# A change to a kernel

A Trainium2 kernel in raw Bass. Each change is traced through the code before it is run; then its result is given, and at the end why.

## The inputs

From the reference program:

~~~python
kernel_name = 'mk_flamingo_gated_d2_seqx_r8_5a418d'
~~~

The reference program's inputs, by name, type and shape:

~~~text
x: float32 [64, 64, 128]
ctx_1024: float32 [64, 64, 128]
mask_BxSxS2_ik1: int32 [64, 64, 64]
g_xattn: float32 [2]
g_ffn: float32 [2]
L0_xattn_w_q: float32 [128, 128]
L0_xattn_b_q: float32 [128]
L0_xattn_w_k: float32 [128, 128]
L0_xattn_b_k: float32 [128]
L0_xattn_w_v: float32 [128, 128]
L0_xattn_b_v: float32 [128]
L0_xattn_w_o: float32 [128, 128]
L0_xattn_b_o: float32 [128]
L0_ffn_Wg: float32 [8, 128]
L0_ffn_W1: float32 [8, 128, 512]
L0_ffn_b1: float32 [8, 512]
L0_ffn_W2: float32 [8, 512, 128]
L0_ffn_b2: float32 [8, 128]
L1_xattn_in_proj_weight: float32 [128, 384]
L1_xattn_in_proj_bias: float32 [384]
L1_xattn_out_proj_weight: float32 [128, 128]
L1_xattn_out_proj_bias: float32 [128]
L1_ffn_w_router: float32 [128, 16]
L1_ffn_w_fc: float32 [16, 128, 64]
L1_ffn_w_gate: float32 [16, 128, 64]
L1_ffn_w_proj: float32 [16, 64, 128]
~~~

## The kernel

This version passes the check below. Parts that the changes do not touch are left out, as marked.

~~~python
from contextlib import ExitStack
import concourse.bass as bass
from concourse import mybir
F32 = mybir.dt.float32
BF16 = mybir.dt.bfloat16
I32 = mybir.dt.int32
U32 = mybir.dt.uint32
ALU = mybir.AluOpType
ACT = mybir.ActivationFunctionType
X = mybir.AxisListType.X
B, S, D = 64, 64, 128
H, DK = 16, 8
HP = H // 2
VW = 2 + 2 * DK
P = 128
NT = B * S // P
E0, HID0 = 8, 512
NC0 = HID0 // P
# ... lines 19 to 24 stand in the diff
EPS = 1e-5
SCALE = DK ** -0.5
# ... lines 27 to 30 left out
        self.t, self.par, self.half = t, par, half
def number(t):
    return Tile(t, t % 2, t // 2)
def pipeline(eng, steps, count):
    most = max(skew for _, skew in steps)
    least = min(0, min(skew for _, skew in steps))
    first = most + 2 + most % 2
    last = count + least
    last -= (last - first) % 2
    def alone(n):
        for step, skew in steps:
# ... lines 42 to 52 left out
def wait(eng, sem, value):
    if not (isinstance(value, int) and value <= 0):
        eng.wait_ge(sem, value)
def apart(eng):
    eng.nop(nofuse=True)
class Chain:
    def __init__(self, eng, sem, t, n):
        self.eng, self.sem, self.base, self.n, self.k = eng, sem, t * n, n, 0
# ... lines 61 to 67 left out
Q = 4
NQ = NT // Q
def run(steps):
    first = min(skew for _, _, skew in steps)
    last = max(skew for _, _, skew in steps)
    for n in range(first, NT + last):
        for step, every, skew in steps:
            if (n - skew) % every == 0 and 0 <= n - skew < NT:
                step((n - skew) // every)
def attention(nc, layer, x_all, w, dram, r, hook, sems):
    with ExitStack() as ctx:
        def sb(name, shape, dt=F32):
            return ctx.enter_context(nc.sbuf_tensor(f"{name}_{layer}", shape, dt))
        def ps(name, shape, dt=F32):
            return ctx.enter_context(nc.psum_tensor(f"{name}_{layer}", shape, dt))
        def sem(name):
            if name not in sems:
                sems[name] = nc.alloc_semaphore(name=name)
# ... lines 86 to 92 stand in the diff
        mask_all = sb("mask_all", [P, Q])
        mask_value = sb("mask_value", [P, Q])
        mask_bias = sb("mask_bias", [P, 2, Q, S], BF16)
# ... lines 96 to 99 left out
        xn = sb("xn", [P, Q, D])
# ... lines 101 to 111 left out
        maxes = sb("maxes", [P, 2, H])
        r_stats = sb("r_stats", [P, 6])
# ... lines 114 to 120 stand in the diff
        X_ps = ps("X_ps", [P, Q, P])
        L_ps = X_ps[:, :, :].rearrange("p u c -> p (u c)")
# ... lines 123 to 128 left out
        Y_ps = ps("Y_ps", [P, Q, P])
        x_in = [sem("x_in0"), sem("x_in1")]
# ... lines 131 to 135 left out
        ln_stats = sem("ln_stats")
# ... lines 137 to 150 left out
        zeroed = sem("zeroed")
# ... lines 152 to 163 left out
        y_added = sem("y_added")
# ... lines 165 to 173 left out
        if masked:
# ... lines 175 to 177 left out
            first = sb("r_first", [P, Q])
# ... lines 179 to 181 left out
            row = sb("r_row", [P, RING], I32)
            choose_chain = sem("choose_chain")
            chosen_ready = sem("chosen_ready")
            ranked = sem("ranked")
            rows_chain = sem("rows_chain")
# ... lines 187 to 219 stand in the diff
                for s in range(2):
                    half = slice(s * S, (s + 1) * S)
                    nc.gpsimd.memset(v_blk[half, :, :, :, :, s:s + 1], 1.0).then_inc(zeroed, 1)
                pool.wait_ge(zeroed, 3)
            def norm(q):
                pool.wait_ge(ln_stats, Q * (q + 1))
                wait(pool, xn_ready, Q * (q - 1))
                nc.gpsimd.tensor_tensor(mv[:, q % 2, :, 1], mv[:, q % 2, :, 1], w["eps"][:, :], ALU.add).then_inc(ln_rstd, 1)
# ... lines 228 to 246 left out
            def r_norm(q):
                pool.wait_ge(r_stats_ready, Q * (q + 1))
                wait(pool, r_xn_ready, Q * (q - 1))
                nc.gpsimd.tensor_tensor(r_mv[:, q % 2, :, 1], r_mv[:, q % 2, :, 1], w["eps"][:, :], ALU.add).then_inc(r_rstd_ready, 1)
                pool.wait_ge(r_rstd_ready, 3 * q + 1)
                nc.gpsimd.tensor_scalar(r_mv[:, q % 2, :, 0], r_mv[:, q % 2, :, 0], -1.0, None, ALU.mult).then_inc(r_rstd_ready, 1)
                nc.gpsimd.tensor_tensor(r_rstd[:, q % 2, :], r_mv[:, q % 2, :, 1], w["minus_half"][:, :], ALU.pow).then_inc(r_rstd_ready, 1)
                pool.wait_ge(r_rstd_ready, 3 * q + 3)
# ... lines 255 to 260 stand in the diff
                                        r_xn[:, t % RING, :], None).then_inc(scattered[t % 4], 16)
            steps = [(norm, Q, -8), (r_norm, Q, 12), (blocks, 1, -2), (add_bias, Q, -4)]
            if masked:
                clear()
                run(steps + [(scatter, 1, 20)])
# ... lines 266 to 277 stand in the diff
                q, u = t // Q, t % Q
# ... lines 279 to 299 left out
                def step(q):
                    act.wait_ge(v_made, 2 * q + h + 1)
                    act.wait_ge(zeroed, 3)
                    wait(act, av_made, Q * (q - 2) + 2 * h + 2)
                    for s in range(2):
                        half = slice(s * S, (s + 1) * S)
                        last = nc.scalar.copy(v_blk[half, q % 2, 2 * h:2 * h + 2, :, :, 2 + s * DK:2 + (s + 1) * DK].rearrange("p u b j d -> p (u b j) d"),
                                              V_ps[half, 2 * h:2 * h + 2, :, :, :].rearrange("p u b j d -> p (u b j) d"))
                    last.then_inc(v_ready, 1)
                return step
            def exp(g):
                def step(t):
                    act.wait_ge(probs_turned, 2 * t + g + 1)
                    wait(act, av_made, t - 1)
                    nc.scalar.activation(probT[:, t % 2, 4 * g:4 * g + 4, :], T_ps[g][:, :, :], ACT.Exp, scale=SCALE).then_inc(probT_ready, 1)
                return step
            def avT_out(q):
                act.wait_ge(av_turned, 2 * q + 2)
                wait(act, y_made, q)
                nc.scalar.copy(avT[:, :, :], Y_ps[:, :, :]).then_inc(avT_ready, 1)
            def r_normed(t):
                q, u = t // Q, t % Q
# ... lines 322 to 328 stand in the diff
                act.wait_ge(r_turned, q + 1)
                wait(act, logits_made, q)
                nc.scalar.copy(r_xnT[:, :, :], X_ps[:, :, :]).then_inc(r_xnT_ready, 1)
            def keep_logits(q):
                act.wait_ge(logits_made, q + 1)
                nc.scalar.copy(r["logits"][:, q * Q:(q + 1) * Q, :], LOG).then_inc(logits_read, 1)
            steps = [(xnT_out, Q, -4), (r_xnT_out, Q, 17), (ctxT_out, Q, -5), (avT_out, Q, 6), (v_out(0), Q, -1), (v_out(1), Q, 0)]
# ... lines 336 to 339 left out
        def _(dve):
            def maximum(g):
                def step(t):
                    heads = slice(g * HP, (g + 1) * HP)
                    dve.wait_ge(scored, t + 1)
                    nc.vector.tensor_reduce(maxes[:, t % 2, heads], S_ps[g][:, :, :], X, ALU.max).then_inc(max_ready, 1)
                return step
            def subtract(g):
                def step(t):
                    heads = slice(g * HP, (g + 1) * HP)
                    dve.wait_ge(max_ready, 2 * t + g + 1)
                    wait(dve, probs_turned, 2 * (t - 2) + g + 1)
                    nc.vector.tensor_tensor(
                        prob[:, t % 2, heads, :], S_ps[g][:, :, :],
                        maxes[:, t % 2, heads].unsqueeze(2).to_broadcast([P, HP, S]), ALU.subtract).then_inc(shifted, 1)
                return step
            def divide(p):
# ... lines 357 to 361 left out
                nc.vector.tensor_tensor(av[:, 2 * h:2 * h + 2, :].rearrange("p u (j r d) -> p (u j) r d", j=HP, r=2),
                                        AV[:, :, 2:].rearrange("p m (r d) -> p m r d", r=2),
                                        rden[:, :, :].unsqueeze(3).to_broadcast([P, 2 * HP, 2, DK]),
                                        ALU.mult).then_inc(divided, 1)
            def add(q):
                xq = x_all[:, q * Q * D:(q + 1) * Q * D].rearrange("p (u d) -> p u d", u=Q)
                dve.wait_ge(y_made, q + 1)
# ... lines 369 to 378 stand in the diff
                dve.wait_ge(bn_done, t + 1)
                wait(dve, ln_ready, t // Q - 1)
                nc.vector.bn_aggr(mv[:, t // Q % 2, t % Q, :], stats[:, :]).then_inc(ln_stats, 1)
            def r_stat(t):
                dve.wait_ge(y_added, t // Q + 1)
                wait(dve, r_stats_ready, t)
                nc.vector.bn_stats(r_stats[:, :], x_all[:, t * D:(t + 1) * D]).then_inc(r_bn_done, 1)
# ... lines 386 to 410 left out
            def rows(q):
# ... lines 412 to 415 left out
                nc.vector.tensor_tensor(r["start"][:, :], r["start"][:, :], RANK[:, Q, :], ALU.add).then_inc(counted, 1)
                step(nc.vector.tensor_tensor(picked[:, :, :], place[:, :, :], chosen[:, :, :], ALU.mult))
                step(nc.vector.tensor_reduce(r["row_all"][:, q * Q:(q + 1) * Q], picked[:, :, :], X, ALU.add))
                for k in range(Q):
                    if q * Q + k >= RING:
                        dve.wait_ge(scattered[k], 16 * ((q * Q - RING) // 4 + 1))
                nc.vector.tensor_copy(row[:, at:at + Q], r["row_all"][:, q * Q:(q + 1) * Q]).then_inc(rows_ready, 1)
# ... lines 423 to 428 stand in the diff
        def _(pe):
            ident = w["ident"]
# ... lines 431 to 445 left out
            def turn_r(q):
                pe.wait_ge(r_xn_ready, Q * (q + 1))
                pe.wait_ge(xnT_ready, min(q + 6, NQ))
                if masked:
# ... lines 450 to 456 stand in the diff
                pe.wait_ge(r_xnT_ready, q + 1)
# ... lines 458 to 460 left out
            def rank(q):
                pe.wait_ge(chosen_ready, q + 1)
                pe.wait_ge(ctxT_ready, min(q + 7, NQ))
                nc.tensor.matmul(RANK[:, 0:Q, :], r["before"][:, :], chosen[:, :, :], start=True, stop=False, skip_group_check=True)
# ... lines 465 to 472 left out
                nc.tensor.matmul(Q_ps[:, :, :], w["wq"][:, :], xnT[:, :, :], start=True, stop=True).then_inc(q_made, 1)
# ... lines 474 to 476 left out
                nc.tensor.matmul(Q_ps[:, :, :], w["wk"][:, :], ctxT[:, q % 2, :, :], start=True, stop=True).then_inc(k_made, 1)
# ... lines 478 to 508 left out
                def step(t):
                    pe.wait_ge(shifted, 2 * t + g + 1)
                    wait(pe, probT_ready, 2 * (t - 1) + g + 1)
                    for j in range(4):
                        pair = prob[:, t % 2, 8 * g + 2 * j:8 * g + 2 * j + 2, :].rearrange("p r k -> p (r k)")
                        last = nc.tensor.transpose(T_ps[g][:, j, :], pair, ident[:, :])
                    last.then_inc(probs_turned, 1)
# ... lines 516 to 535 left out
                    last = nc.tensor.matmul(Y_ps[:, u, :], avT[:, u, :], w["wo"][:, :], start=True, stop=True)
# ... lines 537 to 542 left out
def assign1(nc, r, tg):
    with ExitStack() as ctx:
        def sb(name, shape, dt=F32):
            return ctx.enter_context(nc.sbuf_tensor("a1_" + name, shape, dt))
        def sem(name):
            return ctx.enter_context(nc.semaphore("a1_" + name))
        ALL = [P, NT, E1]
# ... lines 550 to 552 left out
        first = sb("first", [P, 2, NT])
# ... lines 554 to 569 left out
        chain = sem("chain")
# ... lines 571 to 577 left out
        moved = sem("moved")
        moved_out = sem("moved_out")
        block = ctx.enter_context(nc.Block())
        vec = nc.vector
# ... lines 582 to 608 left out
            step(vec.tensor_tensor(r["sent"][:, :, :], over[:, :, :], r["slot"][:, :, :], ALU.add))
# ... lines 610 to 625 left out
        def _(pool):
            def stage(T):
                wait(pool, moved, T.t - 1)
                nc.gpsimd.tensor_copy(xn_now[:, T.par, :], r["xn"][:, bass.ds(T.t * D, D)]).then_inc(staged, 1)
            pipeline(pool, [(stage, 0)], NT)
        @block.scalar
        def _(act):
            act.wait_ge(shift_ready, 2)
            nc.scalar.activation(shifted[:, :, :], shifted[:, :, :], ACT.Exp).then_inc(exp_done, 1)
            nc.scalar.activation(gap[:, :], gap[:, :], ACT.Exp).then_inc(exp_done, 1)
            def out(T):
                act.wait_ge(moved, T.t + 1)
                nc.scalar.copy(r["slotsT"][:, :, bass.ds(T.t * 2, 2), :].rearrange("p e b s -> p b e s"),
                               X_ps[T.par][:, 0:2 * SLOTS].rearrange("p (b e s) -> p b e s", b=2, e=E1)).then_inc(moved_out, 1)
            pipeline(act, [(out, 0)], NT)
        @block.tensor
        def _(pe):
            for k in range(2):
                pe.wait_ge(chosen_ready, k + 1)
                last = nc.tensor.matmul(R_ps[k][:, :, :], r["before"][:, :], chosen_bf[:, k, :, :], start=True, stop=k == 0)
# ... lines 646 to 648 left out
            def move(T):
# ... lines 650 to 652 left out
                nc.tensor.matmul(X_ps[T.par][:, 0:2 * SLOTS], xn_now[:, T.par, :], dispatch[:, T.par, :], start=True,
# ... lines 654 to 659 stand in the diff
        def ps(name, shape, dt=F32):
# ... lines 661 to 712 stand in the diff
                                   r["edges"][:, :].unsqueeze(1).to_broadcast([P, E0, NT]), ALU.is_gt))
            step(vec.tensor_reduce(tiles[:, :], over[:, :, :], X, ALU.add))
# ... lines 715 to 826 stand in the diff
        def sb(name, shape, dt=F32):
            return ctx.enter_context(nc.sbuf_tensor("f1_" + name, shape, dt))
        def sem(name):
            return ctx.enter_context(nc.semaphore("f1_" + name))
        gate, fc, proj, weights_in = (r["f1"][n] for n in ("gate", "fc", "proj", "in"))
        silu = sb("silu", [P, 2, N])
        hid = sb("hid", [P, 2, N])
# ... lines 834 to 836 left out
        up = sem("up")
        silu_done = sem("silu_done")
        hid_ready = sem("hid_ready")
        down = sem("down")
# ... lines 841 to 844 left out
        def _(dve):
            for q in range(PAIRS):
                dve.wait_ge(silu_done, q + 1)
                wait(dve, down, 2 * (q - 1))
                nc.vector.tensor_tensor(hid[:, q % 2, :], F_ps[q % 2][:, :], silu[:, q % 2, :], ALU.mult).then_inc(hid_ready, 1)
# ... lines 850 to 880 left out
def collect(nc, r, x_all, outT, out):
    with ExitStack() as ctx:
        def sb(name, shape, dt=F32):
            return ctx.enter_context(nc.sbuf_tensor("c_" + name, shape, dt))
        def sem(name):
            return ctx.enter_context(nc.semaphore("c_" + name))
# ... lines 887 to 894 left out
        T_ps = [ctx.enter_context(nc.psum_tensor(f"c_T_ps{n}", [P, 512], F32)) for n in range(2)]
        Y_ps = [ctx.enter_context(nc.psum_tensor(f"c_Y_ps{n}", [P, 512], F32)) for n in range(2)]
        staged = sem("staged")
        turned = sem("turned")
        turned_out = sem("turned_out")
        y_ready = sem("y_ready")
        y_out = sem("y_out")
        stored = [sem("stored0"), sem("stored1")]
        block = ctx.enter_context(nc.Block())
        @block.gpsimd
        def _(pool):
            def stage(T):
                wait(pool, turned, T.t - 1)
                nc.gpsimd.tensor_copy(slots_now[:, T.par, :], outT[:, bass.ds(2 * T.t, 2), :, :].rearrange("p b e s -> p (b e s)")).then_inc(staged, 1)
            pipeline(pool, [(stage, 0)], NT)
        @block.scalar
        def _(act):
            def turn_out(T):
                act.wait_ge(turned, T.t + 1)
                wait(act, y_ready, T.t - 1)
                nc.scalar.copy(slots[:, T.par, :, :].rearrange("p b k -> p (b k)"), T_ps[T.par][:, 0:256])
                nc.scalar.copy(combine_now[:, T.par, :, :].rearrange("p b k -> p (b k)"), T_ps[T.par][:, 256:512]).then_inc(turned_out, 1)
            pipeline(act, [(turn_out, 0)], NT)
# ... lines 918 to 955 left out
        def _(sp):
            def store(T):
                sp.wait_ge(y_out, T.t + 1)
                sp.dma_start(out[bass.ds(T.t * P, P), :], final[:, T.par, :]).then_inc(stored[T.par], 16)
            pipeline(sp, [(store, 0)], NT)
            for s in stored:
                sp.wait_ge(s, 16 * NT // 2)
def setup(nc, d, tg, w0, w1, columns, rows):
    with ExitStack() as own:
        def sem(name):
            return own.enter_context(nc.semaphore(name))
# ... lines 967 to 971 left out
        rows_in = sem("rows_in")
        loaded = sem("weights_in")
        tanh_done = sem("tanh_done")
        block = own.enter_context(nc.Block())
        @block.sync
# ... lines 977 to 982 stand in the diff
                nc.gpsimd.memset(what[:, :, :], 0.0)
        @block.scalar
        def _(act):
            act.dma_start(columns[0][:, :], d["columns0"]).then_inc(loaded, 16)
            act.wait_ge(rows_in, 16)
            nc.scalar.activation(tg[:, :], w0["gates"][:, :], ACT.Tanh).then_inc(tanh_done, 1)
        @block.tensor
        def _(pe):
            for n, w in enumerate((w0, w1)):
                pe.wait_ge(bv_laid, n + 1)
                nc.tensor.matmul(B_ps[n][:, 0:D], bv_rows[:, n, :], w["wo"][:, :], start=True,
                                 stop=True).then_inc(bv_wo, 1)
        @block.vector
        def _(dve):
# ... lines 997 to 1003 stand in the diff
            for n, w in enumerate((w0, w1)):
                dve.wait_ge(bv_wo, n + 1)
                nc.vector.tensor_tensor(w["bo"][:, :], w["bo"][:, :], B_ps[n][:, 0:D], ALU.add).then_inc(bo_added, 1)
                dve.wait_ge(bo_added, n + 1)
                nc.vector.tensor_scalar(w["wo"][:, :], w["wo"][:, :], tg[:, n:n + 1], None, ALU.mult)
# ... lines 1009 to 1020 stand in the diff
    out, at = {}, 0
# ... lines 1022 to 1025 left out
def program(nc, d, out):
    with ExitStack() as ctx:
        def sb(name, shape, dt=F32):
            return ctx.enter_context(nc.sbuf_tensor(name, shape, dt))
        x_all = sb("x_all", [P, NT * D])
        tg = sb("tg", [P, 4])
        rows = sb("row_constants", [P, width(IN_ROWS)])
        columns = [sb(f"columns{n}", [P, width(IN_COLUMNS[n])]) for n in range(2)]
        w0 = cut(columns[0], IN_COLUMNS[0])
        w0.update(cut(rows, IN_ROWS))
        w1 = dict(w0)
        w1.update(cut(columns[1], IN_COLUMNS[1]))
        w0.update(bo=w0["bo0"], minus_half=sb("minus_half", [P, Q]), eps=sb("eps", [P, Q]), ident_bf=sb("ident_bf", [P, P], BF16))
# ... lines 1039 to 1048 stand in the diff
        d["casts"] = [(w0["ident_bf"][:, :], w0["ident"][:, :]), (r0["before0_bf"][:, :], r0["before0"][:, :]),
                      (r0["before1_bf"][:, :], r0["before1"][:, :]), (r0["ones1_bf"][:, :], r0["ones1"][:, :])]
        d["ones_bf"] = r0["ones_bf"]
        f1 = r1["f1"] = {"in": ctx.enter_context(nc.semaphore("f1_weights_in"))}
# ... lines 1053 to 1066 stand in the diff
                if t < E0:
                    what = f0["w2"][:, t, :, :]
                elif t < E0 + 2:
# ... lines 1070 to 1078 stand in the diff
        r1["logits"] = sb("logits1", [P, NT, E1])
        with ExitStack() as own:
            r1["slotsT"] = own.enter_context(nc.sbuf_tensor("slotsT", [P, E1, B, CAP], F32))
            experts = [(f1["gate"][:, :, :], d["w_gate"].rearrange("e d h -> d e h"), f1["in"]),
# ... lines 1083 to 1085 left out
            with ExitStack() as kept:
                r1["xn"] = kept.enter_context(nc.sbuf_tensor("xn_all", [P, NT * D], F32))
                attention(nc, 1, x_all, w1, d, r1, {"experts": experts, "act": []}, sems)
# ... lines 1089 to 1092 left out
def kernel(**inputs):
# ... lines 1094 to 1099 left out
    T = B * S
    arrays = {
        "x": i["x"].reshape(T, D), "ctx": i["ctx_1024"].reshape(T, D), "mask": i["mask_BxSxS2_ik1"].reshape(T, S),
    }
# ... lines 1104 to 1108 left out
    bias = i["L1_xattn_in_proj_bias"]
    parts[0].update(bq=i["L0_xattn_b_q"], bk=i["L0_xattn_b_k"], bv=i["L0_xattn_b_v"])
    parts[1].update(bq=bias[:D], bk=bias[D:2 * D], bv=bias[2 * D:])
    parts[2].update(bo0=i["L0_xattn_b_o"], bo1=i["L1_xattn_out_proj_bias"])
    columns, rows = parts[0], parts[2]
# ... lines 1114 to 1119 stand in the diff
    columns["before1"] = ((row < col) & same).astype(np.float32)
    columns["ones1"] = same.astype(np.float32)
    columns["batch_slot"] = (row // S * SLOTS + E1 * CAP).astype(np.float32)
    rows["from_last"] = E1 - np.arange(E1, dtype=np.float32)
    rows["iota"] = np.arange(2 * SLOTS, dtype=np.float32)
# ... lines 1125 to 1137 stand in the diff
    arrays = {k: np.ascontiguousarray(v) for k, v in arrays.items()}
    d = {k: nc.dram_tensor(f"in_{k}", a.shape, my.dt.from_np(a.dtype), kind="ExternalInput").ap() for k, a in arrays.items()}
# ... lines 1140 to 1143 left out
~~~

## The check

Each version is built for the chip and then run in the instruction-level simulator with its race detector on. The run must end, and the outputs must be finite and agree with the reference within bounds. A version can fail by a data race, a semaphore race, a deadlock, NaN or inf, wrong values, a read of memory that it has not written, or a refusal by the build. The simulator fills memory that was never written with NaN and refuses most reads of bytes that still belong to an earlier tile.

## Change 1, to the kernel above

~~~diff
--- before.py
+++ after.py
@@ -19,6 +19,8 @@
 REGION = B * S + P
 MAX_TILES = NT + E0 - 1
 ROWS = E0 * REGION + (MAX_TILES - NT) * P
+PADS = E0 + MAX_TILES - NT
+RW = D + 1
 E1, HID1 = 16, 64
 CAP = 2 * S // E1
 SLOTS = E1 * CAP
@@ -86,7 +88,7 @@
             return sems[name]
         masked = layer == 0
         E = E0 if masked else E1
-        RING = 16
+        RING = NT
         ctx_in = sb("ctx_in", [P, 2, Q, D])
         mask_in = sb("mask_in", [P, 2, Q, S], I32)
         mask_zero = sb("mask_zero", [P, Q, S])
@@ -114,7 +116,7 @@
         r_mv = sb("r_mv", [P, 2, Q, 2])
         r_rstd = sb("r_rstd", [P, 2, Q])
         r_shift = sb("r_shift", [P, 2, Q])
-        r_xn = sb("r_xn", [P, RING, D]) if masked else r["xn"]
+        r_xn = sb("r_xn", [P, RING, RW]) if masked else r["xn"]
         r_xnT = sb("r_xnT", [P, Q, P])
         S_ps = [ps("S_ps0", [P, HP, S]), ps("S_ps1", [P, HP, S])]
         T_ps = [ps("T_ps0", [P, Q, P]), ps("T_ps1", [P, Q, P])]
@@ -187,33 +189,41 @@
             counted = sem("counted")
             rows_ready = sem("rows_ready")
             scattered = [sem(f"scattered{k}") for k in range(4)]
-        else:
-            fetched = [sem(f"fetched{k}") for k in range(4)]
+            kept = sem("kept")
+            pads_ready = sem("pads_ready")
+            ids_ready = sem("ids_ready")
         block = ctx.enter_context(nc.Block())
         @block.sync
         def _(sp):
+            def keep(q):
+                sp.wait_ge(y_added, q + 1)
+                sp.dma_start(r["x_mid"][q * Q * P:(q + 1) * Q * P, :].rearrange("(u p) d -> p u d", p=P),
+                             x_all[:, q * Q * D:(q + 1) * Q * D].rearrange("p (u d) -> p u d", u=Q)).then_inc(kept, 16)
+            if masked:
+                sp.wait_ge(pads_ready, 1)
+                sp.dma_start(r["sorted"][E0 * REGION:ROWS, :].rearrange("(n p) d -> p n d", p=P),
+                             r["pads"][:, E0:, :]).then_inc(kept, 16)
             for q in range(NQ):
                 rows = slice(q * Q * P, (q + 1) * Q * P)
-                if masked:
-                    wait(sp, ln_stats, Q * (q - 1))
-                    sp.dma_start(x_all[:, q * Q * D:(q + 1) * Q * D].rearrange("p (u d) -> p u d", u=Q),
-                                 dram["x"][rows, :].rearrange("(u p) d -> p u d", p=P)).then_inc(x_in[q % 2], 16)
+                wait(sp, ln_stats, Q * (q - 1))
+                sp.dma_start(x_all[:, q * Q * D:(q + 1) * Q * D].rearrange("p (u d) -> p u d", u=Q),
+                             (dram["x"] if masked else r["x_mid"])[rows, :].rearrange("(u p) d -> p u d", p=P)).then_inc(x_in[q % 2], 16)
                 wait(sp, ctx_turned, q - 1)
                 sp.dma_start(ctx_in[:, q % 2, :, :], dram["ctx"][rows, :].rearrange("(u p) d -> p u d", p=P)).then_inc(ctx_loaded[q % 2], 16)
                 if masked:
                     wait(sp, mask_made, q - 1)
                     sp.dma_start(mask_in[:, q % 2, :, :], dram["mask"][rows, :].rearrange("(u p) k -> p u k", p=P)).then_inc(mask_loaded[q % 2], 16)
-                if q == 1:
+                if q == 3:
                     for to, what, done in hook["experts"]:
                         sp.dma_start(to, what).then_inc(done, 16)
+                if masked and q >= 3:
+                    keep(q - 3)
+            if masked:
+                for q in range(NQ - 3, NQ):
+                    keep(q)
+                sp.wait_ge(kept, 16 * (NQ + 1))
         @block.gpsimd
         def _(pool):
-            def fetch(t):
-                if t >= 4:
-                    pool.wait_ge(fetched[t % 4], 16 * (t // 4))
-                pool.indirect_dma_start(x_all[:, t * D:(t + 1) * D], None, r["expert_out"],
-                                        bass.IndirectOffsetOnAxis(ap=r["row_int"][:, t:t + 1], axis=0),
-                                        compute_op=ALU.add).then_inc(fetched[t % 4], 16)
             def clear():
                 nc.gpsimd.memset(v_blk[:, :, :, :, :, :], 0.0).then_inc(zeroed, 1)
                 pool.wait_ge(zeroed, 1)
@@ -255,6 +265,7 @@
                 nc.gpsimd.tensor_tensor(r_shift[:, q % 2, :], r_mv[:, q % 2, :, 0], r_rstd[:, q % 2, :], ALU.mult).then_inc(r_ready, 1)
             def scatter(t):
                 pool.wait_ge(rows_ready, t // Q + 1)
+                pool.wait_ge(ids_ready, 2)
                 if t >= 4:
                     pool.wait_ge(scattered[t % 4], 16 * (t // 4))
                 pool.indirect_dma_start(r["sorted"], bass.IndirectOffsetOnAxis(ap=row[:, t % RING:t % RING + 1], axis=0),
@@ -266,12 +277,8 @@
                 for s in scattered:
                     pool.wait_ge(s, 16 * NT // 4)
             else:
-                for t in range(Q):
-                    fetch(t)
                 clear()
-                for t in range(Q, 2 * Q):
-                    fetch(t)
-                run(steps + [(lambda t: fetch(t + 2 * Q) if t + 2 * Q < NT else None, 1, -8)])
+                run(steps)
         @block.scalar
         def _(act):
             def normed(t):
@@ -322,7 +329,7 @@
                 act.wait_ge(r_ready, q + 1)
                 if masked and t >= RING:
                     act.wait_ge(scattered[t % 4], 16 * ((t - RING) // 4 + 1))
-                to = r_xn[:, t % RING, :] if masked else r_xn[:, t * D:(t + 1) * D]
+                to = r_xn[:, t % RING, 0:D] if masked else r_xn[:, t * D:(t + 1) * D]
                 nc.scalar.activation(to, x_all[:, t * D:(t + 1) * D], ACT.Identity, bias=r_shift[:, q % 2, u:u + 1],
                                      scale=r_rstd[:, q % 2, u:u + 1]).then_inc(r_xn_ready, 1)
             def r_xnT_out(q):
@@ -369,10 +376,7 @@
                 dve.wait_ge(bo_added, q + 1)
                 nc.vector.tensor_tensor(xq, Y_ps[:, :, :], xq, ALU.add).then_inc(y_added, 1)
             def stat(t):
-                if masked:
-                    dve.wait_ge(x_in[t // Q % 2], 16 * (t // Q // 2 + 1))
-                else:
-                    dve.wait_ge(fetched[t % 4], 16 * (t // 4 + 1))
+                dve.wait_ge(x_in[t // Q % 2], 16 * (t // Q // 2 + 1))
                 wait(dve, ln_stats, t)
                 nc.vector.bn_stats(stats[:, :], x_all[:, t * D:(t + 1) * D]).then_inc(bn_done, 1)
             def aggregate(t):
@@ -423,6 +427,10 @@
             steps = [(maximum(0), 1, 0), (subtract(0), 1, 0), (maximum(1), 1, 0), (subtract(1), 1, 0),
                      (divide, 2, 3), (add, Q, 6), (stat, 1, -12), (r_stat, 1, 8), (aggregate, 1, -12), (r_aggregate, 1, 8)]
             if masked:
+                nc.vector.memset(r["pads"][:, :, :], 0.0).then_inc(ids_ready, 1)
+                dve.wait_ge(ids_ready, 1)
+                nc.vector.tensor_copy(r["pads"][:, :, D:RW].rearrange("p n c -> p (n c)").bitcast(I32), r["pad_ids"][:, :]).then_inc(pads_ready, 1)
+                nc.vector.tensor_copy(r_xn[:, :, D:RW].rearrange("p n c -> p (n c)").bitcast(I32), r["ids"][:, :]).then_inc(ids_ready, 1)
                 steps += [(choose, Q, 18), (rows, Q, 19), (mask, Q, -4)]
             run(steps)
         @block.tensor
@@ -450,7 +458,7 @@
                     wait(pe, counted, q)
                 for u in range(Q):
                     t = q * Q + u
-                    from_ = r_xn[:, t % RING, :] if masked else r_xn[:, t * D:(t + 1) * D]
+                    from_ = r_xn[:, t % RING, 0:D] if masked else r_xn[:, t * D:(t + 1) * D]
                     last = nc.tensor.transpose(X_ps[:, u, :], from_, ident[:, :])
                 last.then_inc(r_turned, 1)
             def logit(q):
@@ -654,6 +662,9 @@
                                  stop=True).then_inc(moved, 1)
             pipeline(pe, [(move, 0)], NT)
 def experts0(nc, r, done_with):
+    RINGS = 8
+    DEEP = 4
+    NW = 4
     with ExitStack() as ctx:
         def sb(name, shape, dt=F32):
             return ctx.enter_context(nc.sbuf_tensor("f0_" + name, shape, dt))
@@ -661,52 +672,53 @@
             return ctx.enter_context(nc.psum_tensor("f0_" + name, shape, dt))
         def sem(name):
             return ctx.enter_context(nc.semaphore("f0_" + name))
-        w1, w2, b1, b2, weights_in = (r["f0"][n] for n in ("w1", "w2", "b1", "b2", "in"))
-        zeros = sb("zeros", [P, D])
+        w2, b1, b2, weights_in = (r["f0"][n] for n in ("w2", "b1", "b2", "in"))
+        filled = sb("filled", [P, E0], I32)
         counts = sb("counts", [P, E0])
-        filled = sb("filled", [P, E0], I32)
         over = sb("over", [P, E0, NT])
         tiles = sb("tiles", [P, E0])
+        ends_of = sb("ends_of", [P, E0, E0])
         ends = sb("ends", [P, E0])
-        ends_of = sb("ends_of", [P, E0, E0])
-        passed = sb("passed", [P, MAX_TILES, E0])
-        behind = sb("behind", [P, MAX_TILES, E0])
-        n_passed = sb("n_passed", [P, MAX_TILES])
-        n_behind = sb("n_behind", [P, MAX_TILES])
-        first = sb("first", [P, MAX_TILES])
-        row_tab = sb("row_tab", [P, MAX_TILES], I32)
-        expert_tab = sb("expert_tab", [P, MAX_TILES], I32)
-        closer = sb("closer", [P, E0])
-        beyond = sb("beyond", [P, NT, E0 - 1])
-        moved = sb("moved", [P, NT])
-        table = sem("table")
-        chain = sem("chain")
-        zeroed = sem("zeroed")
-        rows_zeroed = sem("rows_zeroed")
-        rows = sb("rows", [P, 2, D])
+        passed = sb("passed", [P, E0])
+        behind = sb("behind", [P, E0])
+        n_passed = sb("n_passed", [P, 1])
+        n_behind = sb("n_behind", [P, 1])
+        first = sb("first", [P, 1])
+        pair = sb("pair", [P, 2])
+        tab = sb("tab", [2, P], I32)
+        rows = sb("rows", [P, RINGS, RW])
         rowsT = sb("rowsT", [P, 2, P])
-        w1_now = sb("w1_now", [P, 2, HID0])
+        w1 = sb("w1_now", [P, NW, HID0])
         hid = sb("hid", [P, 2, NC0, P])
-        done = sb("done", [P, 2, D])
+        done = sb("done", [P, DEEP, D])
         T_ps = [ps(f"T_ps{n}", [P, 512]) for n in range(2)]
         H_ps = [ps(f"H_ps{n}", [P, NC0, P]) for n in range(2)]
         Y_ps = [ps(f"Y_ps{n}", [P, 512]) for n in range(2)]
-        rows_in = [sem("rows_in0"), sem("rows_in1")]
+        chain = sem("chain")
+        listed = sem("listed")
+        listed_turned = sem("listed_turned")
+        table = sem("table")
+        padded = sem("padded")
+        rows_in = [sem(f"rows_in{k}") for k in range(RINGS)]
+        w1_in = [sem(f"w1_in{k}") for k in range(NW)]
         turned = sem("turned")
         turned_out = sem("turned_out")
-        w1_ready = sem("w1_ready")
         hidden = sem("hidden")
         biased = sem("biased")
         gelu_done = sem("gelu_done")
         y_ready = sem("y_ready")
         y_out = sem("y_out")
-        stored = [sem("stored0"), sem("stored1")]
-        vec, pool, act, pe, sp = nc.vector, nc.gpsimd, nc.scalar, nc.tensor, nc.sync
+        sent = [sem(f"sent{k}") for k in range(DEEP)]
+        vec, act, pe = nc.vector, nc.scalar, nc.tensor
         block = ctx.enter_context(nc.Block())
+        def staggered(steps):
+            for n in range(MAX_TILES + max(skew for _, skew in steps)):
+                for step, skew in steps:
+                    if 0 <= n - skew < MAX_TILES:
+                        step(n - skew)
         @block.vector
         def _(dve):
             step = Chain(dve, chain, 0, 20)
-            vec.memset(zeros[:, :], 0.0).then_inc(zeroed, 1)
             step(vec.tensor_copy(filled[:, :], r["start"][:, :]))
             step(vec.tensor_tensor(counts[:, :], r["start"][:, :], r["region"][:, :], ALU.subtract))
             step(vec.tensor_tensor(over[:, :, :], counts[:, :].unsqueeze(2).to_broadcast([P, E0, NT]),
@@ -715,112 +727,104 @@
             step(vec.tensor_tensor(ends_of[:, :, :], tiles[:, :].unsqueeze(1).to_broadcast([P, E0, E0]),
                                    r["upto"][:, :].rearrange("p (a b) -> p a b", a=E0), ALU.mult))
             step(vec.tensor_reduce(ends[:, :], ends_of[:, :, :], X, ALU.add))
-            step(vec.tensor_tensor(passed[:, :, :], r["tile_no"][:, :].unsqueeze(2).to_broadcast([P, MAX_TILES, E0]),
-                                   ends[:, :].unsqueeze(1).to_broadcast([P, MAX_TILES, E0]), ALU.is_ge))
-            step(vec.tensor_tensor(behind[:, :, :], passed[:, :, :],
-                                   tiles[:, :].unsqueeze(1).to_broadcast([P, MAX_TILES, E0]), ALU.mult))
-            step(vec.tensor_reduce(n_passed[:, :], passed[:, :, :], X, ALU.add))
-            step(vec.tensor_reduce(n_behind[:, :], behind[:, :, :], X, ALU.add))
-            step(vec.tensor_tensor(first[:, :], r["tile_no"][:, :], n_behind[:, :], ALU.subtract))
+            step(vec.tensor_scalar(passed[:, :], ends[:, :], r["tile_at"][:, 0:1], None, ALU.is_le))
+            step(vec.tensor_tensor(behind[:, :], passed[:, :], tiles[:, :], ALU.mult))
+            step(vec.tensor_reduce(n_passed[:, :], passed[:, :], X, ALU.add))
+            step(vec.tensor_reduce(n_behind[:, :], behind[:, :], X, ALU.add))
+            step(vec.tensor_tensor(first[:, :], r["tile_at"][:, 0:1], n_behind[:, :], ALU.subtract))
             step(vec.tensor_scalar(first[:, :], first[:, :], float(P), None, ALU.mult))
-            step(vec.scalar_tensor_tensor(first[:, :], n_passed[:, :], float(REGION), first[:, :], ALU.mult, ALU.add))
-            step(vec.tensor_copy(row_tab[:, :], first[:, :]))
-            step(vec.tensor_scalar(expert_tab[:, :], n_passed[:, :], float(E0 - 1), None, ALU.min))
-            step(vec.tensor_scalar(closer[:, :], tiles[:, :], float(P), -float(REGION), ALU.mult, ALU.add))
-            step(vec.tensor_tensor(beyond[:, :, :], r["row_all"][:, :].unsqueeze(2).to_broadcast([P, NT, E0 - 1]),
-                                   r["region"][:, 1:E0].unsqueeze(1).to_broadcast([P, NT, E0 - 1]), ALU.is_ge))
-            step(vec.tensor_tensor(beyond[:, :, :], beyond[:, :, :],
-                                   closer[:, 0:E0 - 1].unsqueeze(1).to_broadcast([P, NT, E0 - 1]), ALU.mult))
-            step(vec.tensor_reduce(moved[:, :], beyond[:, :, :], X, ALU.add))
-            vec.tensor_tensor(r["row_int"][:, :], r["row_all"][:, :], moved[:, :], ALU.add).then_inc(table, 1)
-            def bias(T):
-                e = dve.value_load(expert_tab[0:1, bass.ds(T.t, 1)], min_val=0, max_val=E0 - 1)
-                dve.wait_ge(hidden, T.t + 1)
-                wait(dve, y_ready, T.t - 1)
-                vec.tensor_tensor(hid[:, T.par, :, :], H_ps[T.par][:, :, :],
+            vec.scalar_tensor_tensor(pair[:, 0:1], n_passed[:, :], float(REGION), first[:, :], ALU.mult, ALU.add).then_inc(listed, 1)
+            vec.tensor_scalar(pair[:, 1:2], n_passed[:, :], float(E0 - 1), None, ALU.min).then_inc(listed, 1)
+            dve.wait_ge(listed_turned, 1)
+            vec.tensor_copy(tab[:, :], T_ps[0][0:2, 0:P]).then_inc(table, 1)
+            dve.wait_ge(table, 1)
+            dve.wait_ge(weights_in, 16 * 3)
+            def bias(t):
+                e = dve.value_load(tab[1:2, t:t + 1], min_val=0, max_val=E0 - 1)
+                dve.wait_ge(hidden, t + 1)
+                wait(dve, y_ready, t - 1)
+                vec.tensor_tensor(hid[:, t % 2, :, :], H_ps[t % 2][:, :, :],
                                   b1[:, bass.ds(e, 1), :].rearrange("p a c -> p (a c)").unsqueeze(2).to_broadcast([P, NC0, P]),
                                   ALU.add).then_inc(biased, 1)
-            def finish(T):
-                e = dve.value_load(expert_tab[0:1, bass.ds(T.t, 1)], min_val=0, max_val=E0 - 1)
-                dve.wait_ge(y_ready, T.t + 1)
-                wait(dve, stored[T.par], T.half * 16)
-                vec.tensor_tensor(done[:, T.par, :], Y_ps[T.par][:, 0:D],
+            def finish(t):
+                e = dve.value_load(tab[1:2, t:t + 1], min_val=0, max_val=E0 - 1)
+                dve.wait_ge(y_ready, t + 1)
+                if t >= DEEP:
+                    dve.wait_ge(sent[t % DEEP], 16 * (t // DEEP))
+                vec.tensor_tensor(done[:, t % DEEP, :], Y_ps[t % 2][:, 0:D],
                                   b2[:, bass.ds(e, 1), :].rearrange("p a c -> p (a c)"), ALU.add).then_inc(y_out, 1)
-            dve.wait_ge(weights_in, 16 * 4)
-            pipeline(dve, [(bias, 1), (finish, 3)], MAX_TILES)
+            staggered([(bias, 1), (finish, 3)])
         @block.sync
         def _(sp):
-            sp.wait_ge(zeroed, 1)
-            sp.dma_start(r["sorted"][E0 * REGION:ROWS, :].rearrange("(n p) d -> p n d", p=P),
-                         zeros[:, :].unsqueeze(1).to_broadcast([P, MAX_TILES - NT, D])).then_inc(rows_zeroed, 16)
             sp.wait_ge(chain, 1)
             for e in range(0, E0, 2):
                 row = sp.value_load(filled[0:1, e:e + 1], min_val=0, max_val=ROWS - P)
-                sp.dma_start(r["sorted"][bass.ds(row, P), :], zeros[:, :]).then_inc(rows_zeroed, 16)
+                sp.dma_start(r["sorted"][bass.ds(row, P), :], r["pads"][:, e, :]).then_inc(padded, 16)
             sp.wait_ge(table, 1)
-            sp.wait_ge(rows_zeroed, 16 * (E0 + 1))
-            def load(T):
-                row = sp.value_load(row_tab[0:1, bass.ds(T.t, 1)], min_val=0, max_val=ROWS - P)
-                wait(sp, turned, T.t - 1)
-                sp.dma_start(rows[:, T.par, :], r["sorted"][bass.ds(row, P), :]).then_inc(rows_in[T.par], 16)
-            def store(T):
-                sp.wait_ge(y_out, T.t + 1)
-                sp.dma_start(r["expert_out"][bass.ds(T.t * P, P), :], done[:, T.par, :]).then_inc(stored[T.par], 16)
-            pipeline(sp, [(load, 0), (store, 6)], MAX_TILES)
-            sp.wait_ge(stored[0], 16 * ((MAX_TILES + 1) // 2))
-            sp.wait_ge(stored[1], 16 * (MAX_TILES // 2))
+            sp.wait_ge(padded, 16 * E0)
+            for t in range(MAX_TILES):
+                row = sp.value_load(tab[0:1, t:t + 1], min_val=0, max_val=ROWS - P)
+                e = sp.value_load(tab[1:2, t:t + 1], min_val=0, max_val=E0 - 1)
+                if t >= RINGS:
+                    sp.wait_ge(sent[t % DEEP], 16 * ((t - RINGS) // DEEP + 1))
+                sp.dma_start(rows[:, t % RINGS, :], r["sorted"][bass.ds(row, P), :]).then_inc(rows_in[t % RINGS], 16)
+                wait(sp, hidden, t - NW + 1)
+                sp.dma_start(w1[:, t % NW, :], r["W1"][bass.ds(e, 1), :, :].rearrange("a d h -> d (a h)")).then_inc(w1_in[t % NW], 16)
         @block.gpsimd
         def _(pool):
-            def weights(T):
-                e = pool.value_load(expert_tab[0:1, bass.ds(T.t, 1)], min_val=0, max_val=E0 - 1)
-                wait(pool, hidden, T.t - 1)
-                pool.tensor_copy(w1_now[:, T.par, :], w1[:, bass.ds(e, 1), :].rearrange("p a c -> p (a c)")).then_inc(w1_ready, 1)
             for s in done_with.values():
                 pool.sem_clear(s)
-            pool.wait_ge(table, 1)
-            pool.wait_ge(weights_in, 16 * 4)
-            pipeline(pool, [(weights, 0)], MAX_TILES)
+            for t in range(MAX_TILES):
+                pool.wait_ge(y_out, t + 1)
+                pool.wait_ge(rows_in[t % RINGS], 16 * (t // RINGS + 1))
+                if t >= DEEP:
+                    pool.wait_ge(sent[t % DEEP], 16 * (t // DEEP))
+                pool.indirect_dma_start(r["x_mid"], bass.IndirectOffsetOnAxis(ap=rows[:, t % RINGS, D:RW].bitcast(I32), axis=0),
+                                        done[:, t % DEEP, :], None, compute_op=ALU.add).then_inc(sent[t % DEEP], 16)
+            for k in range(DEEP):
+                pool.wait_ge(sent[k], 16 * ((MAX_TILES - k + DEEP - 1) // DEEP))
         @block.scalar
-        def _(act):
-            def turn_out(T):
-                act.wait_ge(turned, T.t + 1)
-                wait(act, hidden, T.t - 1)
-                nc.scalar.copy(rowsT[:, T.par, :], T_ps[T.par][:, 0:P]).then_inc(turned_out, 1)
-            def gelu(T):
-                act.wait_ge(biased, T.t + 1)
-                nc.scalar.activation(hid[:, T.par, :, :], hid[:, T.par, :, :], ACT.Gelu).then_inc(gelu_done, 1)
-            act.wait_ge(zeroed, 1)
-            act.wait_ge(chain, 1)
+        def _(eng):
+            eng.wait_ge(chain, 1)
             for e in range(1, E0, 2):
-                row = act.value_load(filled[0:1, e:e + 1], min_val=0, max_val=ROWS - P)
-                act.dma_start(r["sorted"][bass.ds(row, P), :], zeros[:, :]).then_inc(rows_zeroed, 16)
-            pipeline(act, [(gelu, 2), (turn_out, 0)], MAX_TILES)
+                row = eng.value_load(filled[0:1, e:e + 1], min_val=0, max_val=ROWS - P)
+                eng.dma_start(r["sorted"][bass.ds(row, P), :], r["pads"][:, e, :]).then_inc(padded, 16)
+            def turn_out(t):
+                eng.wait_ge(turned, t + 1)
+                wait(eng, hidden, t - 1)
+                act.copy(rowsT[:, t % 2, :], T_ps[t % 2][:, 0:P]).then_inc(turned_out, 1)
+            def gelu(t):
+                eng.wait_ge(biased, t + 1)
+                act.activation(hid[:, t % 2, :, :], hid[:, t % 2, :, :], ACT.Gelu).then_inc(gelu_done, 1)
+            staggered([(gelu, 2), (turn_out, 0)])
         @block.tensor
-        def _(pe):
-            def turn(T):
-                pe.wait_ge(rows_in[T.par], (T.half + 1) * 16)
-                wait(pe, turned_out, T.t - 1)
-                nc.tensor.transpose(T_ps[T.par][:, 0:P], rows[:, T.par, :], r["ident"][:, :]).then_inc(turned, 1)
-            def up(T):
-                pe.wait_ge(turned_out, T.t + 1)
-                pe.wait_ge(w1_ready, T.t + 1)
-                wait(pe, biased, T.t - 1)
+        def _(eng):
+            eng.wait_ge(listed, 2)
+            pe.transpose(T_ps[0][0:2, 0:P], pair[:, :], r["ident"][:, :]).then_inc(listed_turned, 1)
+            eng.wait_ge(table, 1)
+            eng.wait_ge(weights_in, 16 * 3)
+            def turn(t):
+                eng.wait_ge(rows_in[t % RINGS], 16 * (t // RINGS + 1))
+                wait(eng, turned_out, t - 1)
+                pe.transpose(T_ps[t % 2][:, 0:P], rows[:, t % RINGS, 0:D], r["ident"][:, :]).then_inc(turned, 1)
+            def up(t):
+                eng.wait_ge(turned_out, t + 1)
+                eng.wait_ge(w1_in[t % NW], 16 * (t // NW + 1))
+                wait(eng, biased, t - 1)
                 for n in range(NC0):
-                    last = nc.tensor.matmul(H_ps[T.par][:, n, :], w1_now[:, T.par, n * P:(n + 1) * P], rowsT[:, T.par, :],
-                                            start=True, stop=True)
+                    last = pe.matmul(H_ps[t % 2][:, n, :], w1[:, t % NW, n * P:(n + 1) * P], rowsT[:, t % 2, :],
+                                     start=True, stop=True)
                 last.then_inc(hidden, 1)
-            def down(T):
-                e = pe.value_load(expert_tab[0:1, bass.ds(T.t, 1)], min_val=0, max_val=E0 - 1)
-                pe.wait_ge(gelu_done, T.t + 1)
-                wait(pe, y_out, T.t - 1)
+            def down(t):
+                e = eng.value_load(tab[1:2, t:t + 1], min_val=0, max_val=E0 - 1)
+                eng.wait_ge(gelu_done, t + 1)
+                wait(eng, y_out, t - 1)
                 for n in range(NC0):
-                    last = nc.tensor.matmul(Y_ps[T.par][:, 0:D], hid[:, T.par, n, :],
-                                            w2[:, bass.ds(e, 1), n, :].rearrange("p a c -> p (a c)"),
-                                            start=n == 0, stop=n == NC0 - 1)
+                    last = pe.matmul(Y_ps[t % 2][:, 0:D], hid[:, t % 2, n, :],
+                                     w2[:, bass.ds(e, 1), n, :].rearrange("p a c -> p (a c)"),
+                                     start=n == 0, stop=n == NC0 - 1)
                 last.then_inc(y_ready, 1)
-            pe.wait_ge(table, 1)
-            pe.wait_ge(weights_in, 16 * 4)
-            pipeline(pe, [(turn, 0), (up, 1), (down, 3)], MAX_TILES)
+            staggered([(turn, 0), (up, 1), (down, 3)])
 def experts1(nc, r, outT):
     N = B * CAP
     with ExitStack() as ctx:
@@ -977,6 +981,7 @@
         def _(sp):
             sp.dma_start(rows[:, :], d["rows"].partition_broadcast(P)).then_inc(rows_in, 16)
             sp.dma_start(columns[1][:, :], d["columns1"]).then_inc(loaded, 16)
+            sp.dma_start(d["to_ids"][:, :], d["ids"]).then_inc(loaded, 16)
         @block.gpsimd
         def _(pool):
             for what in d["zeros"]:
@@ -997,7 +1002,7 @@
             nc.vector.memset(w0["minus_half"][:, :], -0.5)
             nc.vector.memset(w0["eps"][:, :], EPS)
             nc.vector.memset(d["ones_bf"][:, :], 1.0)
-            dve.wait_ge(loaded, 16 * 2)
+            dve.wait_ge(loaded, 16 * 3)
             dve.wait_ge(tanh_done, 1)
             for n, w in enumerate((w0, w1)):
                 nc.vector.tensor_copy(bv_rows[:, n, :], w["bv"].to_broadcast([P, P])).then_inc(bv_laid, 1)
@@ -1009,12 +1014,12 @@
                 nc.vector.tensor_scalar(w["bo"][:, :], w["bo"][:, :], tg[:, n:n + 1], None, ALU.mult)
             for to, what in d["casts"]:
                 nc.vector.tensor_copy(to, what)
-IN_COLUMNS = [[("wq", D), ("wk", D), ("wv", D), ("wo", D), ("bq", 1), ("bk", 1), ("bv", 1), ("ident", P), ("head_rows", HP),
+IN_COLUMNS = [[("wq", D), ("wk", D), ("wv", D), ("wo", D), ("bq", 1), ("bk", 1), ("bv", 1), ("ident", P), ("head_rows", HP), ("tile_at", 1),
                ("before0", P), ("before1", P), ("ones1", P), ("batch_slot", 1), ("router0", E0),
                ("router1", E1)],
               [("wq", D), ("wk", D), ("wv", D), ("wo", D), ("bq", 1), ("bk", 1), ("bv", 1)]]
 IN_ROWS = [("gates", 4), ("bo0", D), ("bo1", D), ("iota", 2 * SLOTS), ("from_last", E1),
-           ("start", E0), ("region", E0), ("edges", NT), ("upto", E0 * E0), ("tile_no", MAX_TILES)]
+           ("start", E0), ("region", E0), ("edges", NT), ("upto", E0 * E0)]
 def width(parts):
     return sum(n for _, n in parts)
 def cut(whole, parts):
@@ -1039,10 +1044,10 @@
         w1.update(bo=w0["bo1"], minus_half=w0["minus_half"], eps=w0["eps"])
         r0 = dict(w0)
         for name, shape, dt in (("before0_bf", [P, P], BF16), ("before1_bf", [P, P], BF16), ("ones1_bf", [P, P], BF16),
-                                ("ones_bf", [P, P], BF16), ("row_all", [P, NT], F32), ("row_int", [P, NT], I32)):
+                                ("ones_bf", [P, P], BF16), ("row_all", [P, NT], F32)):
             r0[name] = sb(name, shape, dt)
-        r0["sorted"] = nc.dram_tensor("sorted_rows", (ROWS, D), F32, kind="Internal").ap()
-        r0["expert_out"] = nc.dram_tensor("expert_out", (MAX_TILES * P, D), F32, kind="Internal").ap()
+        r0["sorted"] = nc.dram_tensor("sorted_rows", (ROWS, RW), F32, kind="Internal").ap()
+        r0["x_mid"] = nc.dram_tensor("x_mid", (B * S + PADS * P, D), F32, kind="Internal").ap()
         r1 = dict(r0)
         r0.update(before=r0["before0_bf"], ones=r0["ones_bf"], router=r0["router0"])
         r1.update(before=r0["before1_bf"], ones=r0["ones1_bf"], router=r0["router1"])
@@ -1053,14 +1058,18 @@
         for name, shape in (("gate", [P, E1, HID1]), ("fc", [P, E1, HID1]), ("proj", [P, E1, D])):
             f1[name] = sb("f1_" + name, shape)
         d["zeros"] = [f1["proj"]]
+        ids = sb("ids", [P, NT + PADS], I32)
+        r0["ids"], r0["pad_ids"] = ids[:, 0:NT], ids[:, NT:]
+        d["to_ids"] = ids
         setup(nc, d, tg, w0, w1, columns, rows)
         sems = {}
         with ExitStack() as own:
+            r0["pads"] = own.enter_context(nc.sbuf_tensor("pads", [P, PADS, RW], F32))
             f0 = r0["f0"] = {"in": own.enter_context(nc.semaphore("f0_weights_in"))}
-            for name, shape in (("w1", [P, E0, HID0]), ("w2", [P, E0, NC0, D]), ("b1", [P, E0, NC0]), ("b2", [P, E0, D])):
+            for name, shape in (("w2", [P, E0, NC0, D]), ("b1", [P, E0, NC0]), ("b2", [P, E0, D])):
                 f0[name] = own.enter_context(nc.sbuf_tensor("f0_" + name, shape, F32))
-            experts = [(f0["w1"][:, :, :], d["W1"].rearrange("e d h -> d e h"), f0["in"]),
-                       (f0["b1"][:, :, :], d["b1"], f0["in"]),
+            r0["W1"] = d["W1"]
+            experts = [(f0["b1"][:, :, :], d["b1"], f0["in"]),
                        (f0["b2"][:, :, :], d["b2"].partition_broadcast(P), f0["in"]),
                        (f0["w2"][:, :, :, :], d["W2"].rearrange("e (c p) d -> p e c d", p=P), f0["in"])]
             def scale_out(t):
@@ -1070,9 +1079,9 @@
                     what = f0["b2"][:, 4 * (t - E0):4 * (t - E0) + 4, :]
                 else:
                     return
-                nc.scalar.wait_ge(f0["in"], 16 * 4)
+                nc.scalar.wait_ge(f0["in"], 16 * 3)
                 nc.scalar.activation(what, what, ACT.Identity, scale=tg[:, 2:3])
-            attention(nc, 0, x_all, w0, d, r0, {"experts": experts, "act": [(scale_out, 1, 4)]}, sems)
+            attention(nc, 0, x_all, w0, d, r0, {"experts": experts, "act": [(scale_out, 1, 16)]}, sems)
             experts0(nc, r0, sems)
         for name in ("slot", "sent", "prob"):
             r1[name] = sb(name, [P, 2, NT])
@@ -1114,6 +1123,7 @@
     p = np.arange(P)
     columns["ident"] = np.eye(P, dtype=np.float32)
     columns["head_rows"] = (p[:, None] // DK % HP == np.arange(HP)[None, :]).astype(np.float32)
+    columns["tile_at"] = p.astype(np.float32)
     row, col = p[:, None], p[None, :]
     same = row // S == col // S
     columns["before0"] = (row < col).astype(np.float32)
@@ -1125,13 +1135,13 @@
     rows["start"] = rows["region"] = np.arange(E0, dtype=np.float32) * REGION
     rows["edges"] = np.arange(NT, dtype=np.float32) * P
     rows["upto"] = np.tril(np.ones((E0, E0), np.float32)).ravel()
-    rows["tile_no"] = np.arange(MAX_TILES, dtype=np.float32)
     columns["router0"] = i["L0_ffn_Wg"].T
     columns["router1"] = i["L1_ffn_w_router"]
     for n in range(2):
         arrays[f"columns{n}"] = np.concatenate([parts[n][name].reshape(P, k) for name, k in IN_COLUMNS[n]], axis=1)
     arrays["rows"] = np.concatenate([rows[name].reshape(k) for name, k in IN_ROWS])
     arrays["W1"], arrays["W2"], arrays["b2"] = i["L0_ffn_W1"], i["L0_ffn_W2"], i["L0_ffn_b2"]
+    arrays["ids"] = (np.arange(NT + PADS)[None, :] * P + p[:, None]).astype(np.int32)
     arrays["b1"] = i["L0_ffn_b1"].reshape(E0, NC0, P).transpose(2, 0, 1)
     for name in ("w_fc", "w_gate", "w_proj"):
         arrays[name] = i["L1_ffn_" + name]
~~~

### Trace

1. The diff hunk by hunk:
- Constants: PADS and RW are new. RING goes from 16 to NT, and r_xn becomes [P, RING, RW].
- Attention semaphores: kept, pads_ready and ids_ready are new. fetched is gone.
- Attention sync: keep(q) stores x_all to DRAM x_mid. There is a tail store to sorted. x now loads in both layers. The expert loads move from q == 1 to q == 3.
- Attention pool: fetch is gone, and scatter waits for ids_ready.
- Act, PE and DVE: r_xn is sliced 0:D, stat always waits x_in, and pads and ids are written.
- experts0: the tile table is computed by partition and transposed through T_ps[0] into tab. There are rings rows[8], w1[4] and done[4], with semaphores rows_in, w1_in, sent and padded. Results are added into x_mid by indirect DMA.
- Setup and program: the ids load, tile_at, x_mid, pads, three f0 weight loads, and scale_out at skew 16.

2. Shapes and constants. NT = 32, MAX_TILES = 39, PADS = 8 + 39 - 32 = 15, RW = 129, ROWS = 8*4224 + 7*128 = 34688. ids is [P, 47] with largest value 46*128 + 127 = 6015. x_mid has 4096 + 15*128 = 6016 rows, so every index is in bounds. The tail store covers (34688 - 33792)/128 = 7 tiles and pads[:, 8:15] has 7. These close.

3. SBUF. The attention phase loses f0 w1 (16384 bytes) and row_int (128). It gains r_xn 32*129*4 - 16*128*4 = 8320, pads 7740, ids 188 and row 64. The net is about -200 bytes, and the shorter row constants remove more. No space question remains.

4. Are id columns written before they are used? DVE clears pads with an increment of ids_ready and waits 1. It then writes the pad ids (pads_ready) and the r_xn ids (ids_ready reaches 2). Scatter waits ids_ready >= 2, and sync waits pads_ready >= 1 before the tail store. The ids come from setup, where `dve.wait_ge(loaded, 16 * 3)` covers the third load. This closes.

5. Sync order in layer 0, by hand. q = 0: x load into x_in[0], then ctx and mask. q = 1: x load into x_in[1]. q = 2: `wait(sp, ln_stats, Q * (q - 1))` is 4, then x load into x_in[0], whose increments now total 32. q = 3: ln_stats >= 8, x load into x_in[1], then ctx, mask and the expert loads. Then `if masked and q >= 3: keep(q - 3)` runs keep(0). Its first line is `sp.wait_ge(y_added, q + 1)`, a wait for y_added >= 1. The x load of q = 4 stands behind that wait on the same queue.

6. Does DVE produce y_added = 1 without the x load of q = 4? The only printed increment is in add(q), `nc.vector.tensor_tensor(xq, Y_ps[:, :, :], xq, ALU.add).then_inc(y_added, 1)`. The steps list has `(add, Q, 6)` and `(stat, 1, -12)`. run() calls a step at trip n with argument (n - skew) // every.
- n = -12: stat(0) waits x_in[0] >= 16.
- n = -8: stat(4) waits x_in[1] >= 16.
- n = -4: stat(8) waits x_in[0] >= 32.
- n = 0: stat(12) waits x_in[1] >= 32.
- n = 3: stat(15), same group, passes.
- n = 4: stat(16) has t // Q = 4, parity 0, so it waits x_in[0] >= 16 * (4 // 2 + 1) = 48.
- n = 6: add(0), the first trip where n - 6 is 0.

So add(0) is emitted two trips after stat(16).

7. Could the 48 come from elsewhere? x_in[0] is raised by the loads of even q: 0, 2, 4, 6. Loads 0 and 2 give 32. The third is load 4, behind keep(0). Each engine's sequencer takes its own stream in order, so SP cannot issue load 4 past its wait, and DVE cannot reach add(0) past stat(16). SP waits for y_added >= 1, which needs add(0). add(0) stands behind stat(16), which needs x_in[0] = 48, which needs load 4, which stands behind SP's wait. The cycle is closed.

8. Would y_added start above zero? Layer 0 runs first, `sems = {}` is fresh, and setup has no y_added. No initial count opens the cycle. The old loop held no y_added wait between loads, so its SP queue depended only on ln_stats, ctx_turned and mask_made. The removed form had no such cycle.

9. Does the offset hold for later q? keep(k) comes before load k + 4, while add(k) at n = 4k + 6 follows stat(4k + 16) at n = 4k + 4, which needs load k + 4. Every k up to 3 and beyond has the same shape, so the first, k = 0, already stops the run. Layer 1 has no keep.

10. Remaining places, briefly. scale_out at skew 16 waits for 16 * 3 with three DMAs on f0["in"], issued before keep(0), so it closes. In experts0 the rows ring reload at t >= 8 waits sent[t % 4] >= 16 * ((t - 8) // 4 + 1). At t = 8 this is 16, the completion of tile 0. At t = 12 it is 32, tile 4. The slot's previous users are 0 and 4, so this closes.

11. w1 ring: `wait(sp, hidden, t - NW + 1)` at t = 4 is hidden >= 1, which frees slot 0. done ring: finish(4) waits sent[0] >= 16. Pool at t waits y_out, rows_in and sent, all produced upstream. No cycle there.

12. Table: pair [P, 2] is transposed into T_ps[0][0:2, 0:P]. DVE reads it before raising table, and PE waits table before turn(0) overwrites the bank. The largest row is 33792 + 6*128 = 34560 = ROWS - P. `tab[1:2, t:t + 1]` is a register load from partition 1, on which the Trainium skill does not say.

13. Do the pad accumulates touch unwritten data? keep writes x_mid rows 0 to 4095 only, while pad ids start at 4096. "DMA: Bandwidth & Descriptors" in the Trainium skill says that an accumulating DMA reads its destination. Those rows would be NaN. Layer 1 loads only rows 0 to 4095, so the NaN would not reach the output, though the read itself could be objected to. This lies in experts0, after attention layer 0.

14. Weighing. The unwritten pad rows are a possible fault, but they are met only in experts0. The cycle of steps 5 to 7 lies in the first attention, holds on every schedule, and rests on fully printed lines: SP stops at keep(0) and DVE at stat(16). The forecast is a deadlock before any expert tile is processed.

Verdict before the run: it deadlocks (chance of passing: 3 in 100).

### Result

The version deadlocked.

~~~text
DeadlockException: Deadlock detected!
simulate(): machine quiescent with 5 timeline(s) still parked — deadlock:
  Core 0: DVE waits for SP, SP waits for DVE.
  The program has branches, so an instruction said to be still to come may never run.
  Core 0: DVE is stuck at I-1377 (EventSemaphore, just before kernel.py:381): x_in0 (Sem108) is 32 and must be >= 48. SP I-137 (DMACopy, kernel.py:209) would add 16, but comes 1 instruction after I-135, where SP is stuck; 5 more instructions would add to it.
  Core 0: SP is stuck at I-135 (DMACopy, kernel.py:200): y_added (Sem145) is 0 and must be >= 1. DVE I-1423 (TensorTensor, kernel.py:377) would add 1, but comes 28 instructions after I-1377, where DVE is stuck; 15 more instructions would add to it.
  Core 0: PE is stuck at I-2521 (EventSemaphore, just before kernel.py:522): shifted (Sem136) is 10 and must be >= 11. DVE I-1395 (TensorTensor, kernel.py:359) would add 1, but comes 11 instructions after I-1377, where DVE is stuck; 117 more instructions would add to it.
  Core 0: PL is stuck at I-249 (EventSemaphore, just before kernel.py:252): kT_ready (Sem129) is 2 and must be >= 3. ACT I-750 (Activation, kernel.py:305) would add 1, but comes 3 instructions after I-746, where ACT is stuck; 13 more instructions would add to it.
  Core 0: ACT is stuck at I-746 (EventSemaphore, just before kernel.py:321): probs_turned (Sem137) is 10 and must be >= 11. PE I-2525 (Matmult, kernel.py:522) would add 1, but comes 4 instructions after I-2521, where PE is stuck; 117 more instructions would add to it.
~~~

## Trying a fix

Steps 5 to 7 hold: DVE has x_in0 at 32, needs 48; SP has y_added at 0, needs 1. Load k + 4 must precede keep(k), in loop and tail alike. Step 13's unwritten x_mid pad rows, read by the accumulate, get zeros too, counted in kept.

~~~diff
--- before.py
+++ after.py
@@ -204,4 +204,6 @@
                 sp.dma_start(r["sorted"][E0 * REGION:ROWS, :].rearrange("(n p) d -> p n d", p=P),
                              r["pads"][:, E0:, :]).then_inc(kept, 16)
+                sp.dma_start(r["x_mid"][B * S:B * S + PADS * P, :].rearrange("(n p) d -> p n d", p=P),
+                             r["pads"][:, :, 0:D]).then_inc(kept, 16)
             for q in range(NQ):
                 rows = slice(q * Q * P, (q + 1) * Q * P)
@@ -217,10 +219,10 @@
                     for to, what, done in hook["experts"]:
                         sp.dma_start(to, what).then_inc(done, 16)
-                if masked and q >= 3:
-                    keep(q - 3)
+                if masked and q >= 4:
+                    keep(q - 4)
             if masked:
-                for q in range(NQ - 3, NQ):
+                for q in range(NQ - 4, NQ):
                     keep(q)
-                sp.wait_ge(kept, 16 * (NQ + 1))
+                sp.wait_ge(kept, 16 * (NQ + 2))
         @block.gpsimd
         def _(pool):
~~~

Before add(k) at trip 4k + 6, DVE reaches at most stat(4k + 17), group k + 4, now loaded before keep(k). Eight keeps and two pad stores make ten, matching the final wait. The pad store takes zero columns after pads_ready. No space is added. The remaining risk is what the deadlock hid: the tail store beside the indirect scatters, the accumulates into x_mid, and the register loads from partition 1. Chance of passing: 72 in 100.

The patched version passed the check.

The run confirms that keep(k) after load k + 4 cures the deadlock; the patched version was not run on a chip. Each x_mid store of the loop starts one load later. The cause's "in loop and tail alike" is false: NQ is 8, so in the tail, k = 4 to 7, no load k + 4 exists. The zero store for the pad rows was not tested alone, so no run shows that the check needs it.

## Why change 1 failed

The rule is from the code and confirmed by the message: a wait placed in an engine's stream ahead of the instruction that feeds its own condition never ends. Before the change no x load of layer 0 stood behind a wait for a late stage of attention.

A chip would hang too (not run): the waits are unsatisfiable on every schedule, a cause that the Trainium skill's page "Debugging Trainium Hangs" names.

The trace in hindsight. Steps 5 to 7 decided it. Step 9 is false in "Every k up to 3 and beyond has the same shape": NT is 32 and NQ is 8, so load k+4 and stat(4k+16) exist only for k up to 3, and from k = 4 no load stands behind that `keep`. On step 13's doubt, accumulation into x_mid rows from 4096 up that no printed line of the failing version writes beforehand: the failing run stopped earlier, and the patched version zeroes those rows. Its pass shows that the checker accepts step 12's register load from partition 1, and says nothing about a chip.

To carry over. When a store that waits on a late compute stage is put into a load loop on the same queue, list the loads behind it and check, from the step skews, that the compute engine reaches that stage before it waits for any of them.
